# A change to a kernel

A Trainium2 kernel in raw Bass. Each change is traced through the code before it is run; then its result is given, and at the end why.

## The inputs

From the reference program:

~~~python
kernel_name = 'mk_dlrm_tower_d1_rec_r8_ad3c55'
~~~

The reference program's inputs, by name, type and shape:

~~~text
dense_ctx: float32 [2048, 16]
ids: int32 [2048, 39]
tbl_0: float32 [125000, 16]
tbl_1: float32 [1250, 16]
tbl_2: float32 [1250, 16]
tbl_3: float32 [1000, 16]
tbl_4: float32 [12500, 16]
tbl_5: float32 [1250, 16]
tbl_6: float32 [1000, 16]
tbl_7: float32 [125000, 16]
tbl_8: float32 [12500, 16]
tbl_9: float32 [1250, 16]
tbl_10: float32 [12500, 16]
tbl_11: float32 [125000, 16]
tbl_12: float32 [125000, 16]
tbl_13: float32 [12500, 16]
tbl_14: float32 [12500, 16]
tbl_15: float32 [1000, 16]
tbl_16: float32 [125000, 16]
tbl_17: float32 [125000, 16]
tbl_18: float32 [12500, 16]
tbl_19: float32 [125000, 16]
tbl_20: float32 [12500, 16]
tbl_21: float32 [1000, 16]
tbl_22: float32 [125000, 16]
tbl_23: float32 [12500, 16]
tbl_24: float32 [1000, 16]
tbl_25: float32 [1250, 16]
tbl_26: float32 [12500, 16]
tbl_27: float32 [1250, 16]
tbl_28: float32 [125000, 16]
tbl_29: float32 [12500, 16]
tbl_30: float32 [1000, 16]
tbl_31: float32 [12500, 16]
tbl_32: float32 [1250, 16]
tbl_33: float32 [1250, 16]
tbl_34: float32 [1000, 16]
tbl_35: float32 [12500, 16]
tbl_36: float32 [125000, 16]
tbl_37: float32 [1000, 16]
tbl_38: float32 [1000, 16]
W_top1: float32 [272, 512]
b_top1: float32 [512]
W_top2: float32 [512, 256]
b_top2: float32 [256]
W_top3: float32 [256, 1]
L0_rec_w0: float32 [39, 39, 128]
L0_rec_w1: float32 [39, 64, 128]
L0_rec_w2: float32 [39, 64, 128]
L0_rec_b0: float32 [128]
L0_rec_b1: float32 [128]
L0_rec_b2: float32 [128]
~~~

## The kernel

This version passes the check below. Lines that stand in the diff are not repeated here, as marked.

~~~python
from contextlib import ExitStack
import concourse.bass as bass
from concourse import mybir
FP32 = mybir.dt.float32
FP32R = mybir.dt.float32r
I32 = mybir.dt.int32
ALU = mybir.AluOpType
ACT = mybir.ActivationFunctionType
B, F0, D = 2048, 39, 16
S = 128
HALF = S // 2
U1, U2, DENSE = 512, 256, 16
BT = B // 128
DQ = 4
SLOTS = BT * D // DQ
C = DQ * 128
HG, KG = 5, 4
# ... lines 18 to 60 stand in the diff
    if t < 0 or j != SUM_STEP[layer]:
        return None
    c = g - layer - (1 if layer == 2 else 0)
    return c if 0 <= c < SLOTS else None
def sums(t):
# ... lines 66 to 86 stand in the diff
        key = (events, n, j)
        if key not in _known:
            _known[key] = events(PER_IT * n + j)
        return _known[key]
    if isinstance(it, int):
        return at(it)
    assert at(1) > 0
    each = at(2) - at(1)
    assert all(at(n) == at(1) + (n - 1) * each for n in range(2, BT - 1))
    return it * each + (at(1) - each)
# ... lines 97 to 104 stand in the diff
            return ctx.enter_context(nc.sbuf_tensor(name, shape, dt))
        def sem(name):
            return ctx.enter_context(nc.semaphore(name))
        ids_sb = sb("ids_sb", [128, F0], I32)
        emb = sb("emb", [128, F0 * D])
        emb_now = sb("emb_now", [128, 2, F0, D])
        x_t = sb("x_t", [2 * F0, C])
        x_rep = sb("x_rep", [128, 4, HG, C])
        x_rep0 = sb("x_rep0", [128, C])
        x_rot = sb("x_rot", [128, NB0, C])
# ... lines 115 to 143 stand in the diff
        z = [ctx.enter_context(nc.psum_tensor(f"z{n}", [128, C], FP32)) for n in range(3)]
        rep = ctx.enter_context(nc.psum_tensor("rep", [128, 4, C], FP32))
        side = ctx.enter_context(nc.psum_tensor("side", [128, C], FP32))
        stage1 = prod[:, 0:2].rearrange("p r t c -> p (r t c)")[:, 0:KG * HG * S]
        stage2 = prod[:, 2:4].rearrange("p r t c -> p (r t c)")[:, 0:KG * HG * S]
        stage = {1: stage1.rearrange("p (k h s) -> p k h s", k=KG, h=HG),
                 2: stage2.rearrange("p (k h s) -> p k h s", k=KG, h=HG)}
# ... lines 151 to 161 stand in the diff
        ids_in = sem("ids_in")
        gathered = sem("gathered")
        emb_moved = sem("emb_moved")
        x_out = sem("x_out")
# ... lines 166 to 172 stand in the diff
        low_pool = sem("low_pool")
        contracted = sem("contracted")
# ... lines 175 to 181 stand in the diff
        y_free = sem("y_free")
        block = ctx.enter_context(nc.Block())
        def each_iteration(engine, body):
            body(0, range(PER_IT))
# ... lines 186 to 206 stand in the diff
                    rows = scratch[3 * t:3 * t + F0]
                    window = bass.AP(tensor=rows.tensor, offset=rows.offset, ap=[[C, F0], [C, 3], [1, C]])
                    sp.dma_start(x_rot[0:ROWS0, t], window).then_inc(x_in, 16)
# ... lines 210 to 258 stand in the diff
        def _(pool):
            def lookup(f):
                nc.gpsimd.indirect_dma_start(
                    emb[:, f * D:(f + 1) * D], None, tables[f],
# ... lines 263 to 270 stand in the diff
                nc.gpsimd.tensor_tensor(prod_l[:, j % RING, n], prod[:, j % RING, n],
                                        prod_h[:, j % RING, n].bitcast(FP32), ALU.subtract).then_inc(low_pool, 1)
            def add_up(it, j, layer):
                t = absolute(it, j)
                c = column_of(t, layer)
                if c is None:
                    return
                turn = count(sums, it, j)
                pool.wait_ge(layer_read, turn)
                wait(pool, summed, turn - 1)
                nc.gpsimd.tensor_tensor(half_sum[:].rearrange("p a b -> p (a b)"), r[layer][:, 0:256],
                                        r[layer][:, 256:512], ALU.add).then_inc(halved, 1)
                pool.wait_ge(halved, turn)
                if c % 4 == 0:
                    nc.gpsimd.tensor_tensor(acc[layer][:], half_sum[:, 0], half_sum[:, 1], ALU.add).then_inc(summed, 1)
                    return
                nc.gpsimd.tensor_tensor(dim_sum[:], half_sum[:, 0], half_sum[:, 1], ALU.add).then_inc(quartered, 1)
                pool.wait_ge(quartered, count(later_sums, it, j))
                if c % 4 < 3:
                    ins = nc.gpsimd.tensor_tensor(acc[layer][:], acc[layer][:], dim_sum[:], ALU.add)
                else:
# ... lines 292 to 313 stand in the diff
                act.wait_ge(gathered, n * (16 * F0))
                nc.scalar.activation(emb_now[:].rearrange("p a f d -> p a (f d)"),
                                     emb[:].unsqueeze(1).to_broadcast([128, 2, F0 * D]), ACT.Copy).then_inc(emb_moved, 1)
            def x_side(it, n, sides_done):
                wait(act, x_out, n * 16)
                act.wait_ge(side_ready, sides_done)
                nc.scalar.activation(x_t[:], side[0:2 * F0, :], ACT.Copy).then_inc(side_read, 1)
            def top_side(it, n, sides_done):
                act.wait_ge(side_ready, sides_done)
                if n == 0:
                    for m in range(U1 // 128):
                        ins = nc.scalar.activation(h1[:, m], side[:, m * 128:(m + 1) * 128], ACT.Relu,
                                                   bias=bt1_sb[:, m:m + 1])
                elif n == 1:
                    for m in range(U2 // 128):
                        ins = nc.scalar.activation(h2[:, m], side[:, m * 128:(m + 1) * 128], ACT.Relu,
                                                   bias=bt2_sb[:, m:m + 1])
                else:
                    act.wait_ge(y_free, it * 16)
                    ins = nc.scalar.activation(y_sb[:], side[0:1, 0:128], ACT.Copy)
                ins.then_inc(side_read, 1)
            def read_layer(it, j, layer):
                t = absolute(it, j)
# ... lines 337 to 352 stand in the diff
                    g = t // STEPS
                    if j == 3 * STEPS + 1 and (not isinstance(it, int) or it < BT - 1):
# ... lines 355 to 365 stand in the diff
                        nc.scalar.activation(prod_h[:, j % RING, 0:ns], prod[:, j % RING, 0:ns],
                                             ACT.Copy).then_inc(rounded, 1)
            act.wait_ge(w0_sum, 1)
            for i, tile in enumerate(SPLIT0):
                ins = nc.scalar.activation(w0h[:, i], stage0a[:, tile], ACT.Copy)
# ... lines 371 to 377 stand in the diff
            x_side(0, 0, 1)
            each_iteration(act, body)
        @block.vector
        def _(dve):
            def multiply(it, j):
                t = absolute(it, j)
                if not has_chunk(t):
                    return
                g, (layer, first, n, _) = t // STEPS, CHUNKS[j % STEPS]
                dst = prod[:, j % RING, 0:n]
                if layer == 0 and first == 0:
                    dve.wait_ge(x_in, (it * 4 + (g % 4 + 1)) * (16 * X_LOADS))
                if layer == 0:
                    a = x_rep0[:].unsqueeze(1).to_broadcast([128, n, C])
                    b = x_rot[:, first:first + n]
                else:
                    kg, hg = first // HG, first % HG
                    a = x_rep[:, (g - layer) % 4, hg:hg + n]
# ... lines 396 to 434 stand in the diff
            dve.wait_ge(wh_ready, 1)
            for i, tile in enumerate(FULL0):
                nc.vector.tensor_copy(w0f[:, i], stage0a[:, tile])
            for i, tile in enumerate(SPLIT0):
                ins = nc.vector.tensor_tensor(w0l[:, i], stage0a[:, tile], w0h[:, i].bitcast(FP32), ALU.subtract)
# ... lines 440 to 446 stand in the diff
            dve.wait_ge(wl_ready, 3)
            each_iteration(dve, body)
        @block.tensor
        def _(pe):
            def x_side(g, sides_done):
                wait(pe, side_read, sides_done - 1)
                for i in range(DQ):
                    x = emb_now[:, :, :, g % 4 * DQ + i].rearrange("p a f -> p (a f)")
                    ins = nc.tensor.transpose(side[0:2 * F0, i * 128:(i + 1) * 128], x, ident[:])
                ins.then_inc(side_ready, 1)
            def top_side(it, n, sides_done):
# ... lines 458 to 469 stand in the diff
                            ins = nc.tensor.matmul(side[:, m * 128:(m + 1) * 128],
                                                   wt2_sb[:, k, m * 128:(m + 1) * 128], h1[:, k],
                                                   start=(k == 0), stop=(k == U1 // 128 - 1))
                else:
                    for k in range(U2 // 128):
# ... lines 475 to 492 stand in the diff
                    return
                layer, first, n, ns = CHUNKS[j % STEPS]
                k, place = j % STEPS, j % RING
                begin, end = k == FIRST[layer], k == LAST[layer]
                acc_z = z[layer][:]
                if begin:
                    wait(pe, layer_read, count(sums, it, j - k + SUM_STEP[layer] - (0 if layer == 2 else STEPS)))
# ... lines 500 to 506 stand in the diff
                if layer == 0:
# ... lines 508 to 519 stand in the diff
                    if np_ and i == ns - 1:
                        pe.wait_ge(low_pool, count(pool_subs, it, j))
                    ins = nc.tensor.matmul(acc_z, w_high[i], prod_l[:, place, i], start=False,
                                           stop=end and i == ns - 1)
                ins.then_inc(contracted, 1)
# ... lines 525 to 531 stand in the diff
                            pe.wait_ge(emb_moved, it + 2)
# ... lines 533 to 541 stand in the diff
            pe.wait_ge(wl_ready, 3)
            each_iteration(pe, body)
def kernel(**inputs):
    import numpy as np
    import concourse.bacc as bacc
    from concourse.bass_utils import run_bass_kernel_spmd
    def a(name):
        return np.asarray(inputs[name])
    order0 = np.concatenate([np.arange(HALF, S), np.arange(0, HALF)])
# ... lines 551 to 557 stand in the diff
            for h in range(F0):
                k, p = (h + delta) % F0, 3 * h + jj
                if delta <= F0 // 2:
                    w0a[p, tile] = w0[h, k]
                    if delta:
                        w0b[p, tile] = w0[k, h]
    w12 = []
    for name in ("L0_rec_w1", "L0_rec_w2"):
        w = a(name)
# ... lines 567 to 593 stand in the diff
    arrays = {k: np.ascontiguousarray(v) for k, v in arrays.items()}
    nc = bacc.Bacc("TRN2", target_bir_lowering=False, num_devices=1)
    t = {k: nc.dram_tensor(f"in_{k}", v.shape, mybir.dt.from_np(v.dtype), kind="ExternalInput").ap()
# ... lines 597 to 602 stand in the diff
~~~

## The check

Each version is built for the chip and then run in the instruction-level simulator with its race detector on. The run must end, and the outputs must be finite and agree with the reference within bounds. A version can fail by a data race, a semaphore race, a deadlock, NaN or inf, wrong values, a read of memory that it has not written, or a refusal by the build. The simulator fills memory that was never written with NaN and refuses most reads of bytes that still belong to an earlier tile.

## Change 1, to the kernel above

~~~diff
--- before.py
+++ after.py
@@ -18,43 +18,49 @@
 NB0 = 7
 STEPS = 20
 PER_IT = 4 * STEPS
-RING = 4
-LAG = 3
+RING = 5
+LEAD = 3
+COPY_AHEAD = 2
+SPLIT0, FULL0 = (0, 2, 4, 6), (1, 3, 5)
+SPLIT_HG = {1: (0, 1, 3), 2: (0, 1, 3, 4)}
+FULL_HG = {n: tuple(hg for hg in range(HG) if hg not in SPLIT_HG[n]) for n in (1, 2)}
+MAX_SPLIT = 2
+POOL_RESTS = (6, 10, 14, 18)
 CHUNKS = [(0, 0, 2, 1), (0, 2, 2, 1), (0, 4, 2, 1), (0, 6, 1, 1)]
 for _layer in (1, 2):
     for _kg in range(KG):
-        CHUNKS += [(_layer, _kg * HG, 3, 2), (_layer, _kg * HG + 3, 2, 1)]
+        for _hg, _n in ((0, 3), (3, 2)):
+            _split = sum(hg in SPLIT_HG[_layer] for hg in range(_hg, _hg + _n))
+            CHUNKS.append((_layer, _kg * HG + _hg, _n, _split))
 LAST = {0: 3, 1: 11, 2: 19}
 FIRST = {0: 0, 1: 4, 2: 12}
-SPLIT0 = (0, 2, 4, 6)
-FULL0 = (1, 3, 5)
-SPLIT_HG = (0, 1, 3)
-FULL_HG = (2, 4)
-MAX_SPLIT = 2
-SUM_STEP = {0: LAST[0] + LAG + 1, 1: LAST[1] + LAG + 1, 2: LAST[2] + LAG + 1 - STEPS}
-LOOKUP_STEPS = 3 * STEPS
-X_STEP = 3
+SUM_STEP = {0: LAST[0] + RING + 1, 1: LAST[1] + RING + 1, 2: LAST[2] + RING + 1 - STEPS}
+PERIOD_START = -(STEPS - 2)
+LOOKUP_END = 55
+TOP_STEPS = (11, 15, 19)
+TOP_DONE = 2 * STEPS + TOP_STEPS[2]
+X_STEP = 1
 ROWS0 = 3 * F0
 X_ROWS = F0 + 3 * NB0
 X_LOADS = HG + 1 + NB0
-def pool_split(q, j):
-    layer, _, _, ns = CHUNKS[j % STEPS]
-    if layer == 0:
-        return 1
-    if q == 3:
-        return 1
-    return 1 if ns == 1 or j % 4 == 0 else 0
+def pool_split(j):
+    return 0 if j % STEPS in POOL_RESTS else 1
 def has_chunk(t):
     g, layer = t // STEPS, CHUNKS[t % STEPS][0]
     return t >= 0 and layer <= g < SLOTS + layer
 def chunks(t):
     return sum(has_chunk(s) for s in range(t + 1))
-def selections(t):
-    return sum(has_chunk(s) and CHUNKS[s % STEPS][0] > 0 and CHUNKS[s % STEPS][1] % HG == 0 for s in range(t + 1))
+def replica(s):
+    return has_chunk(s) and CHUNKS[s % STEPS][0] > 0 and CHUNKS[s % STEPS][1] % HG == 0
+def replicas(t):
+    return sum(replica(s) for s in range(t + 1))
+def kg_replicas(t, kg):
+    return sum(replica(s) and CHUNKS[s % STEPS][1] // HG == kg for s in range(t + 1))
+replicas_of = [lambda t, kg=kg: kg_replicas(t, kg) for kg in range(KG)]
 def pool_subs(t):
-    return sum(has_chunk(s) and pool_split(s // STEPS % 4, s % STEPS) > 0 for s in range(t + 1))
+    return sum(has_chunk(s) and pool_split(s) > 0 for s in range(t + 1))
 def dve_subs(t):
-    return sum(has_chunk(s) and CHUNKS[s % STEPS][3] > pool_split(s // STEPS % 4, s % STEPS)
+    return sum(has_chunk(s) and CHUNKS[s % STEPS][3] > pool_split(s)
                for s in range(t + 1))
 def column_of(t, layer):
     g, j = t // STEPS, t % STEPS
@@ -66,21 +72,18 @@
     return sum(column_of(s, layer) is not None for s in range(t + 1) for layer in range(3))
 def later_sums(t):
     return sum((column_of(s, layer) or 0) % 4 > 0 for s in range(t + 1) for layer in range(3))
-def lows(t):
-    return sum(column_of(s, layer) is not None for s in range(t + 1) for layer in range(2))
 def side_use(t):
     g, j = t // STEPS, t % STEPS
     if t < 0:
         return None
     if g + 1 < SLOTS and j == X_STEP:
         return "x"
-    if g % 4 == 2 and 1 <= g // 4 <= BT and j in (13, 15, 17):
-        return (j - 13) // 2
+    if g % 4 == 2 and 1 <= g // 4 <= BT and j in TOP_STEPS:
+        return TOP_STEPS.index(j)
     return None
 def sides(t):
     return 1 + sum(side_use(s) is not None for s in range(t + 1))
-TOP_DONE = 2 * STEPS + 17
-N_LOADS = 5 + 4 + 6
+N_LOADS = 5 + len(FULL_HG[1]) + len(FULL_HG[2]) + 5
 _known = {}
 def count(events, it, j):
     def at(n):
@@ -97,8 +100,8 @@
 def wait(engine, sem, value):
     if not isinstance(value, int) or value > 0:
         engine.wait_ge(sem, value)
-def build(nc, ids, tables, dense_t, w0a, w0b, w1, w2, biases, wt1, wt1d, wt2, wt3, bt1, bt2,
-          sel_in, ident_in, out):
+def build(nc, ids, tables, dense_t, w0a, w0b, w1, w2, biases, wt1, wt2, wt3, bt1, bt2,
+          ident_dram, out):
     ctx = ExitStack()
     with ctx:
         def sb(name, shape, dt=FP32):
@@ -115,29 +118,25 @@
         prod = sb("prod", [128, RING, 3, C])
         prod_h = sb("prod_h", [128, RING, MAX_SPLIT, C], FP32R)
         prod_l = sb("prod_l", [128, RING, MAX_SPLIT, C], FP32R)
-        NS = len(SPLIT_HG)
         w0h = sb("w0h", [128, len(SPLIT0), S], FP32R)
         w0l = sb("w0l", [128, len(SPLIT0), S], FP32R)
         w0f = sb("w0f", [128, len(FULL0), S])
-        wh = {n: sb(f"w{n}h", [128, KG, NS, S], FP32R) for n in (1, 2)}
-        wl = {n: sb(f"w{n}l", [128, KG, NS, S], FP32R) for n in (1, 2)}
-        wf = {n: sb(f"w{n}f", [128, KG, HG - NS, S]) for n in (1, 2)}
-        sel = sb("sel", [128, KG, 128], FP32R)
+        wh = {n: sb(f"w{n}h", [128, KG, len(SPLIT_HG[n]), S], FP32R) for n in (1, 2)}
+        wl = {n: sb(f"w{n}l", [128, KG, len(SPLIT_HG[n]), S], FP32R) for n in (1, 2)}
+        wf = {n: sb(f"w{n}f", [128, KG, len(FULL_HG[n]), S]) for n in (1, 2)}
         ident = sb("ident", [128, 128])
         bias = sb("bias", [128, 3])
         r = {n: sb(f"r{n}", [128, C]) for n in range(3)}
-        xk = {n: sb(f"xk{n}", [128, 2, C], FP32R) for n in range(2)}
+        xk_rep = sb("xk_rep", [128, KG, C])
         half_sum = sb("half_sum", [128, 2, 128])
         dim_sum = sb("dim_sum", [128, 128])
         acc = {n: sb(f"acc{n}", [128, 128]) for n in range(3)}
         logits = {n: sb(f"logits{n}", [128, 128]) for n in range(3)}
         wt1_sb = sb("wt1_sb", [128, 3, U1])
-        wt1d_sb = sb("wt1d_sb", [DENSE, U1])
         wt2_sb = sb("wt2_sb", [128, U1 // 128, U2])
         wt3_sb = sb("wt3_sb", [128, U2 // 128])
         bt1_sb = sb("bt1_sb", [128, U1 // 128])
         bt2_sb = sb("bt2_sb", [128, U2 // 128])
-        dense_sb = sb("dense_sb", [DENSE, 128])
         h1 = sb("h1", [128, U1 // 128, 128])
         h2 = sb("h2", [128, U2 // 128, 128])
         y_sb = sb("y_sb", [1, 128])
@@ -151,11 +150,10 @@
         stage0 = x_rep[:, 3].rearrange("p t c -> p (t c)")
         stage0a = stage0[:, 0:NB0 * S].rearrange("p (t s) -> p t s", s=S)
         stage0b = stage0[:, NB0 * S:2 * NB0 * S].rearrange("p (t s) -> p t s", s=S)
-        stage_sel = x_rep[:, 2, 0]
         scratch = nc.dram_tensor("scratch", (X_ROWS, C), FP32, kind="Internal").ap()
-        consts_in = sem("consts_in")
+        scratch_k = {n: nc.dram_tensor(f"scratch_k{n}", (HALF, C), FP32, kind="Internal").ap() for n in range(2)}
+        ident_in = sem("ident_in")
         weights_in = sem("weights_in")
-        sel_ready = sem("sel_ready")
         w0_sum = sem("w0_sum")
         wh_ready = sem("wh_ready")
         wl_ready = sem("wl_ready")
@@ -166,7 +164,7 @@
         x_in = sem("x_in")
         pads = sem("pads")
         dense_in = sem("dense_in")
-        selected = sem("selected")
+        copied = sem("copied")
         multiplied = sem("multiplied")
         rounded = sem("rounded")
         low_dve = sem("low_dve")
@@ -175,7 +173,8 @@
         side_ready = sem("side_ready")
         side_read = sem("side_read")
         layer_read = sem("layer_read")
-        xk_low = sem("xk_low")
+        xk_out = {n: sem(f"xk_out{n}") for n in range(2)}
+        xk_in = [sem(f"xk_in{kg}") for kg in range(KG)]
         summed = sem("summed")
         halved = sem("halved")
         quartered = sem("quartered")
@@ -186,21 +185,20 @@
             with engine.Fori(1, BT - 1) as it:
                 body(it, range(PER_IT))
             body(BT - 1, range(PER_IT))
-            body(BT, range(3 * STEPS))
+            body(BT, range(3 * STEPS + LEAD))
         def absolute(it, j):
             return PER_IT * (it if isinstance(it, int) else 1) + j
         @block.sync
         def _(sp):
             def values(*counts):
                 return [c if isinstance(c, int) else sp.snap(c) for c in counts]
-            def replicate(it, q, g):
-                n = it * 4 + (q + 1)
-                transposed, loaded, products, written = values(
-                    count(sides, it, q * STEPS + X_STEP), n * (16 * X_LOADS),
-                    count(chunks, it, q * STEPS + LAST[0]), n * 16 + 16)
+            def x_to_scratch(it, q):
+                transposed, loaded = values(count(sides, it, q * STEPS + X_STEP), (it * 4 + (q + 1)) * (16 * X_LOADS))
                 sp.wait_ge(side_read, transposed)
                 wait(sp, x_in, loaded)
                 sp.dma_start(scratch, x_t[0:X_ROWS]).then_inc(x_out, 16)
+            def x_replicas(it, q):
+                products, written = values(count(chunks, it, q * STEPS + LAST[0]), (it * 4 + (q + 2)) * 16)
                 wait(sp, multiplied, products)
                 sp.wait_ge(x_out, written)
                 for t in range(NB0):
@@ -210,49 +208,90 @@
                 sp.dma_start(x_rep0[0:ROWS0], scratch[0:F0].unsqueeze(1).to_broadcast([F0, 3, C])).then_inc(x_in, 16)
                 for hg in range(HG):
                     rows = scratch[8 * hg:8 * hg + 8].unsqueeze(0).to_broadcast([16, 8, C])
-                    sp.dma_start(x_rep[:, g, hg], rows).then_inc(x_in, 16)
+                    sp.dma_start(x_rep[:, (q + 1) % 4, hg], rows).then_inc(x_in, 16)
+            def columns_before(it, q, behind):
+                n = it * 4 + (q - behind)
+                return None if isinstance(it, int) and not 0 <= n < SLOTS else n
+            def xk_to_scratch(it, q, layer):
+                if columns_before(it, q, layer) is None:
+                    return
+                read, copies = values(count(sums, it, q * STEPS + SUM_STEP[layer]),
+                                      count(replicas, it, q * STEPS + LAST[layer + 1]))
+                sp.wait_ge(layer_read, read)
+                wait(sp, copied, copies)
+                half = slice(HALF, S) if layer == 0 else slice(0, HALF)
+                sp.dma_start(scratch_k[layer], r[layer][half]).then_inc(xk_out[layer], 16)
+            def xk_replica(it, q, layer, kg):
+                n = columns_before(it, q, layer + 1)
+                if n is None:
+                    return
+                before = FIRST[1] + 2 * kg if layer == 1 else FIRST[2] + 2 * kg - STEPS
+                copies, written = values(count(replicas, it, q * STEPS + before), n * 16 + 16)
+                wait(sp, copied, copies)
+                if kg == 0:
+                    sp.wait_ge(xk_out[layer], written)
+                rows = scratch_k[layer][16 * kg:16 * kg + 16].unsqueeze(1).to_broadcast([16, 8, C])
+                sp.dma_start(xk_rep[:, kg], rows).then_inc(xk_in[kg], 16)
+            def slot(it, q, x=True):
+                xk_replica(it, q, 1, 0)
+                if x:
+                    x_to_scratch(it, q)
+                xk_replica(it, q, 1, 1)
+                if x:
+                    x_replicas(it, q)
+                xk_replica(it, q, 1, 2)
+                xk_replica(it, q, 1, 3)
+                xk_to_scratch(it, q, 0)
+                for kg in range(KG):
+                    xk_replica(it, q + 1, 0, kg)
+                xk_to_scratch(it, q, 1)
             sp.dma_start(ids_sb[:], ids[0:128, :]).then_inc(ids_in, 16)
             sp.dma_start(y_sb[:], dense_t[0:1, 0:128]).then_inc(y_free, 16)
-            sp.dma_start(stage_sel, sel_in).then_inc(consts_in, 16)
-            sp.dma_start(ident[:], ident_in).then_inc(consts_in, 16)
+            sp.dma_start(ident[:], ident_dram).then_inc(ident_in, 16)
             loads = [(stage0a, w0a), (stage0b, w0b),
                      (stage1, w1.rearrange("p k h s -> p (k h s)")), (stage2, w2.rearrange("p k h s -> p (k h s)")),
                      (bias[:], biases)]
             for n, w in ((1, w1), (2, w2)):
-                for i, hg in enumerate(FULL_HG):
+                for i, hg in enumerate(FULL_HG[n]):
                     loads.append((wf[n][:, :, i], w[:, :, hg]))
-            loads += [(wt1_sb[:], wt1), (wt1d_sb[:], wt1d), (wt2_sb[:], wt2), (wt3_sb[:], wt3),
+            loads += [(wt1_sb[:], wt1), (wt2_sb[:], wt2), (wt3_sb[:], wt3),
                       (bt1_sb[:], bt1), (bt2_sb[:], bt2)]
             for dst, src in loads:
                 sp.dma_start(dst, src).then_inc(weights_in, 16)
             assert len(loads) == N_LOADS
-            def next_ids(it):
-                sp.wait_ge(gathered, (it + 1) * (16 * F0))
-                sp.dma_start(ids_sb[:], ids[bass.ds((it + 1) * 128, 128), :]).then_inc(ids_in, 16)
+            def next_ids(n):
+                wait_for, = values(n * (16 * F0) + 16 * F0)
+                sp.wait_ge(gathered, wait_for)
+                sp.dma_start(ids_sb[:], ids[bass.ds((n + 1) * 128, 128), :]).then_inc(ids_in, 16)
             def result(it):
-                sp.wait_ge(side_read, count(sides, it, TOP_DONE - PER_IT))
-                sp.dma_start(dense_sb[:], dense_t[:, bass.ds((it - 1) * 128, 128)]).then_inc(dense_in, 16)
                 sp.wait_ge(side_read, count(sides, it, TOP_DONE))
                 sp.dma_start(out[bass.ds(it - 1, 1), :], y_sb[:]).then_inc(y_free, 16)
+            def dense(it):
+                logits_done, = values(count(sums, it, SUM_STEP[1]))
+                sp.wait_ge(summed, logits_done)
+                sp.dma_start(logits[1][0:DENSE], dense_t[:, bass.ds((it - 1) * 128, 128)]).then_inc(dense_in, 16)
+            def period(n):
+                if not isinstance(n, int) or n < BT - 1:
+                    next_ids(n)
+                for q in range(-1, 3):
+                    slot(n, q)
+                    if q == 1 and (not isinstance(n, int) or n > 0):
+                        dense(n)
+                if not isinstance(n, int) or n > 0:
+                    result(n)
             sp.wait_ge(pads, 1)
-            sp.wait_ge(sel_ready, 1)
             sp.wait_ge(wl_ready, 1)
-            replicate(0, -1, 0)
-            def body(it):
-                last = isinstance(it, int) and it == BT - 1
-                if not last:
-                    next_ids(it)
-                for q in range(3):
-                    replicate(it, q, q + 1)
-                result(it)
-                if not last:
-                    replicate(it, 3, 0)
+            x_to_scratch(0, -1)
+            x_replicas(0, -1)
             next_ids(0)
-            for q in range(4):
-                replicate(0, q, (q + 1) % 4)
-            with sp.Fori(1, BT - 1) as it:
-                body(it)
-            body(BT - 1)
+            for q in range(3):
+                slot(0, q)
+            with sp.Fori(1, BT - 1) as n:
+                period(n)
+            period(BT - 1)
+            slot(BT, -1, False)
+            slot(BT, 0, False)
+            dense(BT)
             result(BT)
             sp.wait_ge(y_free, 16 * (BT + 1))
         @block.gpsimd
@@ -263,8 +302,7 @@
                     bass.IndirectOffsetOnAxis(ids_sb[:, f:f + 1], 0)).then_inc(gathered, 16)
             def low_part(it, j):
                 t = absolute(it, j)
-                q = t // STEPS % 4
-                if not (has_chunk(t) and pool_split(q, j % STEPS)):
+                if not (has_chunk(t) and pool_split(j)):
                     return
                 n = CHUNKS[j % STEPS][3] - 1
                 pool.wait_ge(rounded, count(chunks, it, j))
@@ -292,22 +330,29 @@
                     wait(pool, side_read, count(sides, it, TOP_DONE - (0 if layer == 0 else PER_IT)))
                     ins = nc.gpsimd.tensor_tensor(logits[layer][:], acc[layer][:], dim_sum[:], ALU.add)
                 ins.then_inc(summed, 1)
-            def body(it, steps):
+            def period(it, steps):
+                look_up = not isinstance(it, int) or it < BT - 1
+                spread = LOOKUP_END - steps[0]
+                if look_up:
+                    pool.wait_ge(ids_in, (it + 2) * 16)
+                    pool.wait_ge(emb_moved, it + 1)
                 for j in steps:
-                    look_up = j < LOOKUP_STEPS and (not isinstance(it, int) or it < BT - 1)
-                    if j == 0 and look_up:
-                        pool.wait_ge(ids_in, (it + 2) * 16)
-                        pool.wait_ge(emb_moved, it + 1)
                     low_part(it, j)
-                    if look_up:
-                        for f in range(j * F0 // LOOKUP_STEPS, (j + 1) * F0 // LOOKUP_STEPS):
+                    if look_up and j < LOOKUP_END:
+                        i = j - steps[0]
+                        for f in range(i * F0 // spread, (i + 1) * F0 // spread):
                             lookup(f)
                     for layer in range(3):
-                        add_up(it, j, layer)
+                        add_up(it, j - 1, layer)
             pool.wait_ge(ids_in, 16)
             for f in range(F0):
                 lookup(f)
-            each_iteration(pool, body)
+            end = PER_IT + PERIOD_START
+            period(0, range(end))
+            with pool.Fori(1, BT - 1) as it:
+                period(it, range(PERIOD_START, end))
+            period(BT - 1, range(PERIOD_START, PER_IT))
+            period(BT, range(3 * STEPS))
         @block.scalar
         def _(act):
             def move_lookups(n):
@@ -337,16 +382,21 @@
                 c = column_of(t, layer)
                 if c is None:
                     return
-                act.wait_ge(contracted, count(chunks, it, j - LAG - 1))
+                act.wait_ge(contracted, count(chunks, it, j - RING - 1))
                 wait(act, summed, count(sums, it, j - STEPS))
                 if layer < 2:
-                    wait(act, xk_low, count(lows, it, j - STEPS))
-                ins = nc.scalar.activation(r[layer][:], z[layer][:], ACT.Relu, bias=bias[:, layer:layer + 1])
-                if layer < 2:
-                    p = slice(HALF, S) if layer == 0 else slice(0, HALF)
-                    ins = nc.scalar.activation(xk[layer][p, c % 2], z[layer][p, :], ACT.Relu,
-                                               bias=bias[p, layer:layer + 1])
-                ins.then_inc(layer_read, 1)
+                    wait(act, xk_out[layer], (it * 4 + (t // STEPS % 4 - layer)) * 16)
+                nc.scalar.activation(r[layer][:], z[layer][:], ACT.Relu,
+                                     bias=bias[:, layer:layer + 1]).then_inc(layer_read, 1)
+            def copy_replica(it, j):
+                t = absolute(it, j)
+                if not replica(t):
+                    return
+                layer, first, _, _ = CHUNKS[j % STEPS]
+                kg = first // HG
+                act.wait_ge(xk_in[kg], count(replicas_of[kg], it, j) * 16)
+                wait(act, multiplied, count(chunks, it, j - COPY_AHEAD - 1))
+                nc.scalar.activation(rep[:, kg], xk_rep[:, kg], ACT.Copy).then_inc(copied, 1)
             def body(it, steps):
                 for j in steps:
                     t = absolute(it, j)
@@ -355,11 +405,12 @@
                         move_lookups(it + 2)
                     for layer in range(3):
                         read_layer(it, j, layer)
-                    use = side_use(t)
+                    copy_replica(it, j + COPY_AHEAD)
+                    use = side_use(t - LEAD)
                     if use == "x":
-                        x_side(it, it * 4 + (g % 4 + 1), count(sides, it, j))
+                        x_side(it, it * 4 + (g % 4 + 1), count(sides, it, j - LEAD))
                     elif use is not None:
-                        top_side(it, use, count(sides, it, j))
+                        top_side(it, use, count(sides, it, j - LEAD))
                     if has_chunk(t):
                         ns = CHUNKS[j % STEPS][3]
                         act.wait_ge(multiplied, count(chunks, it, j))
@@ -371,7 +422,7 @@
             ins.then_inc(wh_ready, 1)
             act.wait_ge(weights_in, 16 * N_LOADS)
             for n in (1, 2):
-                for i, hg in enumerate(SPLIT_HG):
+                for i, hg in enumerate(SPLIT_HG[n]):
                     ins = nc.scalar.activation(wh[n][:, :, i], stage[n][:, :, hg], ACT.Copy)
                 ins.then_inc(wh_ready, 1)
             move_lookups(1)
@@ -396,39 +447,26 @@
                     b = rep[:, kg].unsqueeze(1).to_broadcast([128, n, C])
                 wait(dve, contracted, count(chunks, it, j - RING))
                 if layer:
-                    dve.wait_ge(selected, count(selections, it, j))
+                    dve.wait_ge(copied, count(replicas, it, j))
                 nc.vector.tensor_tensor(dst, a, b, ALU.mult).then_inc(multiplied, 1)
             def low_part(it, j):
                 t = absolute(it, j)
                 if not has_chunk(t):
                     return
                 ns = CHUNKS[j % STEPS][3]
-                n = ns - pool_split(t // STEPS % 4, j % STEPS)
+                n = ns - pool_split(j)
                 if n == 0:
                     return
                 dve.wait_ge(rounded, count(chunks, it, j))
                 nc.vector.tensor_tensor(prod_l[:, j % RING, 0:n], prod[:, j % RING, 0:n],
                                         prod_h[:, j % RING, 0:n].bitcast(FP32), ALU.subtract).then_inc(low_dve, 1)
-            def xk_low_part(it, j, layer):
-                t = absolute(it, j)
-                c = column_of(t, layer)
-                if c is None:
-                    return
-                hi, lo = (slice(HALF, S), slice(0, HALF)) if layer == 0 else (slice(0, HALF), slice(HALF, S))
-                dve.wait_ge(layer_read, count(sums, it, j))
-                nc.vector.tensor_tensor(xk[layer][lo, c % 2], r[layer][hi], xk[layer][hi, c % 2].bitcast(FP32),
-                                        ALU.subtract).then_inc(xk_low, 1)
             def body(it, steps):
                 for j in steps:
                     multiply(it, j)
                     low_part(it, j - 1)
-                    for layer in range(2):
-                        xk_low_part(it, j, layer)
             for t in (x_rep0[96:128], x_rot[96:128].rearrange("p t c -> p (t c)")):
                 ins = nc.vector.memset(t, 0.0)
             ins.then_inc(pads, 1)
-            dve.wait_ge(consts_in, 32)
-            nc.vector.tensor_copy(sel[:].rearrange("p t s -> p (t s)"), stage_sel).then_inc(sel_ready, 1)
             dve.wait_ge(weights_in, 16 * N_LOADS)
             nc.vector.tensor_tensor(stage0a, stage0a, stage0b, ALU.add).then_inc(w0_sum, 1)
             dve.wait_ge(w0_sum, 1)
@@ -440,7 +478,7 @@
             ins.then_inc(wl_ready, 1)
             for n in (1, 2):
                 dve.wait_ge(wh_ready, n + 1)
-                for i, hg in enumerate(SPLIT_HG):
+                for i, hg in enumerate(SPLIT_HG[n]):
                     ins = nc.vector.tensor_tensor(wl[n][:, :, i], stage[n][:, :, hg], wh[n][:, :, i].bitcast(FP32),
                                                   ALU.subtract)
                 ins.then_inc(wl_ready, 1)
@@ -458,12 +496,11 @@
                 pe.wait_ge(side_read, sides_done - 1)
                 if n == 0:
                     pe.wait_ge(dense_in, it * 16)
-                    pe.wait_ge(summed, count(sums, it, 2 * STEPS + 12))
+                    pe.wait_ge(summed, count(sums, it, 2 * STEPS + SUM_STEP[2]))
                     for m in range(U1 // 128):
                         o, cols = side[:, m * 128:(m + 1) * 128], slice(m * 128, (m + 1) * 128)
                         for n in range(3):
-                            nc.tensor.matmul(o, wt1_sb[:, n, cols], logits[n][:], start=(n == 0), stop=False)
-                        ins = nc.tensor.matmul(o, wt1d_sb[:, cols], dense_sb[:], start=False, stop=True)
+                            ins = nc.tensor.matmul(o, wt1_sb[:, n, cols], logits[n][:], start=(n == 0), stop=(n == 2))
                 elif n == 1:
                     for m in range(U2 // 128):
                         for k in range(U1 // 128):
@@ -475,18 +512,6 @@
                         ins = nc.tensor.matmul(side[0:1, 0:128], wt3_sb[:, k:k + 1], h2[:, k],
                                                start=(k == 0), stop=(k == U2 // 128 - 1))
                 ins.then_inc(side_ready, 1)
-            def select(it, j):
-                t = absolute(it, j)
-                if not has_chunk(t):
-                    return
-                g, (layer, first, n, _) = t // STEPS, CHUNKS[j % STEPS]
-                if layer and first % HG == 0:
-                    kg = first // HG
-                    if kg == 0:
-                        pe.wait_ge(xk_low, count(lows, it, j - j % STEPS - 1))
-                    wait(pe, multiplied, count(chunks, it, j - 2))
-                    nc.tensor.matmul(rep[:, kg], sel[:, kg], xk[layer - 1][:, (g - layer) % 2],
-                                     start=True, stop=True).then_inc(selected, 1)
             def contract(it, j):
                 t = absolute(it, j)
                 if not has_chunk(t):
@@ -500,7 +525,7 @@
                 pe.wait_ge(multiplied, count(chunks, it, j))
                 kg, hg = first // HG, first % HG
                 for i in range(ns, n):
-                    w = w0f[:, FULL0.index(first + i)] if layer == 0 else wf[layer][:, kg, FULL_HG.index(hg + i)]
+                    w = w0f[:, FULL0.index(first + i)] if layer == 0 else wf[layer][:, kg, FULL_HG[layer].index(hg + i)]
                     nc.tensor.matmul(acc_z, w, prod[:, place, i], start=begin and i == ns, stop=False)
                 begin = begin and n == ns
                 pe.wait_ge(rounded, count(chunks, it, j))
@@ -508,12 +533,12 @@
                     w_high = [w0h[:, SPLIT0.index(first + i)] for i in range(ns)]
                     w_low = [w0l[:, SPLIT0.index(first + i)] for i in range(ns)]
                 else:
-                    w_high = [wh[layer][:, kg, SPLIT_HG.index(hg + i)] for i in range(ns)]
-                    w_low = [wl[layer][:, kg, SPLIT_HG.index(hg + i)] for i in range(ns)]
+                    w_high = [wh[layer][:, kg, SPLIT_HG[layer].index(hg + i)] for i in range(ns)]
+                    w_low = [wl[layer][:, kg, SPLIT_HG[layer].index(hg + i)] for i in range(ns)]
                 for i in range(ns):
                     nc.tensor.matmul(acc_z, w_high[i], prod_h[:, place, i], start=begin and i == 0, stop=False)
                     nc.tensor.matmul(acc_z, w_low[i], prod_h[:, place, i], start=False, stop=False)
-                np_ = pool_split(t // STEPS % 4, k)
+                np_ = pool_split(k)
                 if ns > np_:
                     pe.wait_ge(low_dve, count(dve_subs, it, j))
                 for i in range(ns):
@@ -525,7 +550,6 @@
             def body(it, steps):
                 for j in steps:
                     t = absolute(it, j)
-                    select(it, j)
                     use = side_use(t)
                     if use == "x":
                         if j == 3 * STEPS + X_STEP:
@@ -533,9 +557,8 @@
                         x_side(t // STEPS + 1, count(sides, it, j))
                     elif use is not None:
                         top_side(it, use, count(sides, it, j))
-                    contract(it, j - LAG)
-            pe.wait_ge(consts_in, 32)
-            pe.wait_ge(sel_ready, 1)
+                    contract(it, j)
+            pe.wait_ge(ident_in, 16)
             pe.wait_ge(emb_moved, 1)
             x_side(0, 1)
             pe.wait_ge(weights_in, 16 * N_LOADS)
@@ -551,7 +574,6 @@
     w0 = a("L0_rec_w0")[:, :, order0]
     w0a = np.zeros((128, NB0, S), w0.dtype)
     w0b = np.zeros((128, NB0, S), w0.dtype)
-    sel = np.zeros((128, KG, 128), np.float32)
     for tile in range(NB0):
         for jj in range(3):
             delta = 3 * tile + jj
@@ -567,27 +589,22 @@
         padded = np.zeros((HG * 8, HALF, S), w.dtype)
         padded[:F0] = w
         w12.append(padded.reshape(HG, 8, KG, 16, S).transpose(3, 1, 2, 0, 4).reshape(128, KG, HG, S))
-    for p in range(128):
-        for kg in range(KG):
-            k = 16 * kg + p // 8
-            sel[[k, HALF + k], kg, p] = 1
     wt1 = a("W_top1")
     wt1_layers = np.zeros((128, 3, U1), wt1.dtype)
     wt1_layers[:HALF, 0] = wt1[:HALF]
     wt1_layers[HALF:, 1] = wt1[HALF:S]
     wt1_layers[:, 2] = wt1[S:2 * S]
+    wt1_layers[:DENSE, 1] = wt1[2 * S:]
     arrays = {
         "ids": a("ids"),
         "dense_t": a("dense_ctx").T,
         "w0a": w0a, "w0b": w0b, "w1": w12[0], "w2": w12[1],
         "biases": np.stack([a("L0_rec_b0")[order0], a("L0_rec_b1"), a("L0_rec_b2")], axis=1),
         "wt1": wt1_layers,
-        "wt1d": wt1[2 * S:],
         "wt2": a("W_top2").reshape(U1 // 128, 128, U2).transpose(1, 0, 2),
         "wt3": a("W_top3")[:, 0].reshape(U2 // 128, 128).T,
         "bt1": a("b_top1").reshape(U1 // 128, 128).T,
         "bt2": a("b_top2").reshape(U2 // 128, 128).T,
-        "sel": sel.reshape(128, -1),
         "ident": np.eye(128, dtype=np.float32),
     }
     arrays.update({f"tbl_{f}": a(f"tbl_{f}") for f in range(F0)})
@@ -597,6 +614,6 @@
          for k, v in arrays.items()}
     out = nc.dram_tensor("out", (BT, 128), FP32, kind="ExternalOutput").ap()
     build(nc, t["ids"], [t[f"tbl_{f}"] for f in range(F0)], t["dense_t"], t["w0a"], t["w0b"], t["w1"], t["w2"],
-          t["biases"], t["wt1"], t["wt1d"], t["wt2"], t["wt3"], t["bt1"], t["bt2"], t["sel"], t["ident"], out)
+          t["biases"], t["wt1"], t["wt2"], t["wt3"], t["bt1"], t["bt2"], t["ident"], out)
     r = run_bass_kernel_spmd(nc, [{f"in_{k}": v for k, v in arrays.items()}], core_ids=[0])
     return r.results[0]["out"].reshape(B, 1)
~~~

### Trace

1. Hunks, in order.
- Constants: `RING` 4 to 5, `LAG` gone, `LEAD`, `COPY_AHEAD`, per-layer `SPLIT_HG`/`FULL_HG`, `SUM_STEP` = {0: 9, 1: 17, 2: 5}, `TOP_STEPS`, `X_STEP = 1`, `pool_split`, `replica` counters.
- `side_use`, `N_LOADS`, `build` arguments.
- SBUF: `sel`, `xk`, `wt1d_sb`, `dense_sb` go; `xk_rep` comes; `prod*` grow.
- DRAM `scratch_k`; semaphores `copied`, `xk_out`, `xk_in`, `ident_in`.
- `each_iteration` tail becomes `3 * STEPS + LEAD`.
- SP: `slot`, `period`, `dense`, `xk_to_scratch`, `xk_replica`, a new tail.
- Pool: shifted `period`; sums one step later.
- ACT: `read_layer`, `copy_replica`, sides delayed by `LEAD`.
- DVE: waits on `copied`; the low-part helper for `xk` goes.
- PE: `select` removed, `contract(it, j)`, dense folded into `wt1`.
- Host: `wt1_layers[:DENSE, 1]`.

2. Space, bytes per partition. Up to `x_rot`: 156 + 2496 + 4992 + 2048 + 40960 + 2048 + 14336 = 67036. `prod` 30720, `prod_h` and `prod_l` 20480 each: 138716. `w0*` 5632: 144348. `wh` 14336, `wl` 14336, `wf` 6144: 179164. `ident` 512, `bias` 12, `r` 6144, `xk_rep` 8192: 194024. `half_sum`, `dim_sum`, `acc`, `logits` 4608: 198632. `wt1_sb` 6144, `wt2_sb` 4096, three small ones 32, `h1` 2048, `h2` 1024, `y_sb` 512: 212488. The Trainium skill's SBUF page leaves about 208 KiB, 212992, after the descriptor scratch. It fits by a few hundred bytes; padding of the small tensors adds under 100. Tight, but no overflow shown.

3. Load counts. `FULL_HG[1]` = (2, 4) and `FULL_HG[2]` = (2,), so `loads` has 5 + 3 + 5 = 13 entries; `N_LOADS` = 5 + 2 + 1 + 5 = 13. Layer 2 chunks have splits (2, 2); the second has n = ns = 2, so `begin = begin and n == ns` keeps it right, and the first chunk of a layer still starts on its full tile. Closed.

4. Ring. `multiply` waits `count(chunks, it, j - RING)` on `contracted`, so slot j % 5 was contracted five chunks earlier; 80 is divisible by 5, so `j % RING` stays consistent across trips. Pool uses negative j from -18, and Python's modulo gives the same slots. Closed.

5. `rep` in PSUM. Does ACT overwrite a bank DVE still reads? The copy for step 12 (kg 0, layer 2) waits `count(chunks, it, j - COPY_AHEAD - 1)`, through step 9; the layer 1 readers of kg 0 are steps 4 and 5. For kg 3: step 18 waits through 15, readers 10 and 11. The next slot's step 24 waits through 21, readers 12 and 13. DVE waits `copied`. Different kg are different 2 KiB banks. ACT may write PSUM in FP32. Closed.

6. `scratch_k` and `r`. `xk_to_scratch` for layer 0 waits `layer_read` at step 9 and `copied` through step 11, so all four readers of the previous column have been consumed. ACT rewrites `r[layer]` only after `xk_out` reaches 16 times the column number, that is, after the last store from it landed. `xk_rep[:, kg]` is refilled only after the preceding copy of that kg: `FIRST[1] + 2 * kg` for source layer 1, the previous slot's `12 + 2 * kg` for source layer 0. One DMA per semaphore is in flight. Closed.

7. x path. `x_to_scratch` waits every earlier `x_in` load before overwriting `scratch`; `x_replicas` waits `multiplied` through `LAST[0]` and `x_out`. For (0, -1): `x_out` target 16. For (0, 2): 64, four columns. `x_rep[:, (q + 1) % 4]` last held column g-3, whose layer 2 products lie in slot g-1. Closed.

8. Sides. ACT serves PE sides of steps 1, 11, 15, 19 at 4, 14, 18, 22. PE at step 21 waits `side_read` from ACT step 22; ACT needs chunk 21 multiplied, and DVE then needs only chunk 16 contracted, which PE has passed. Closed.

9. Dense. `logits[1][0:DENSE]` is written after `summed` reaches the layer 1 sum of the first slot of the period, which wrote `logits[1]`. PE waits `dense_in` and the layer 2 sum at step 45. Host rows 0 to 15 of layer 1 hold dense weights and rows 16 to 63 are zero. Closed.

10. Middle SP cycle: can a slot stall? Order: layer 2 replica 0, x, replica 1, x replicas, replicas 2 and 3, `xk_to_scratch` 0, four layer 1 replicas of slot q+1, `xk_to_scratch` 1. The copy of step 12 needs only the first. The next slot's copy of step 4 needs the layer 0 store and a copy of step 12. None of these waits on a later one. Closed in steady state.

11. First slots. `columns_before` returns None for negative columns: slot 0 loads no layer 2 replica, slot 2 loads n = 0. `has_chunk` for layer 2 begins at g = 2. They agree.

12. Last slots. `SLOTS` = 16 * 16 / 4 = 64. `has_chunk` permits layer 2 while `g < SLOTS + layer`, so g = 65 still has layer 2 chunks, for column 63. Which SP call loads those replicas? `xk_replica(it, q, 1, kg)` in `slot(it, q)` has n = it * 4 + q - 2. Column 63 needs it * 4 + q = 65, that is `slot(BT, 1)`.

13. The SP tail is `period(BT - 1)`, `slot(BT, -1, False)`, `slot(BT, 0, False)`, `dense(BT)`, `result(BT)`. `period(BT - 1)` runs `for q in range(-1, 3)`, slots 59 to 62. The two calls are slots 63 and 64, with n = 61 and 62. No call has g = 65. Could another function load it? `xk_replica(it, q + 1, 0, kg)` inside slot 64 is source layer 0 with n = 64, outside 0..63, so it returns. `xk_to_scratch(16, 0, 1)` stores column 63 in `scratch_k[1]`, and nothing reads it.

14. Counts on `xk_in[0]`. Source layer 0: columns 0 to 63, 64 DMAs. Source layer 1: columns 0 to 62, 63 DMAs. Total 127, value 2032. ACT runs `body(BT, range(3 * STEPS + LEAD))`; at j = 30 `copy_replica(it, 32)` has t = 1312, g = 65, step 12, so `replica(t)` holds. `count(replicas_of[0], 16, 32)` = 64 + 64 = 128, and `act.wait_ge(xk_in[kg], ... * 16)` waits for 2048. The semaphore stops at 2032.

15. Consequence. ACT stops at that wait; `copied` never reaches the value DVE needs for the first layer 2 chunk of slot 65, so PE and Pool stop too. SP reaches `result(BT)`, where `side_read` for `TOP_DONE` never comes since ACT serves the sides. No engine can release another.

16. Weighing. The missing replica load is certain on every schedule and ends the run before the last output row. The buffers traced in steps 4 to 9 show no race that would stop it earlier; the narrow SBUF margin is the only rival, and its sum fits. The forecast is a hang in the last block.

Verdict before the run: it deadlocks (chance of passing: 3 in 100).

### Result

The version deadlocked.

~~~text
DeadlockException: Deadlock detected!
simulate(): machine quiescent with 9 timeline(s) still parked — deadlock:
  Core 0: ACT waits for DVE, DVE waits for PE, PE waits for PL, PL waits for ACT.
  The program has branches, so an instruction said to be still to come may never run.
  Core 0: ACT is stuck at I-2149 (Activation, kernel.py:417): multiplied (Sem113) is 52 and must be >= 53. DVE I-3395 (TensorTensor, kernel.py:451) would add 1, but comes 1 instruction after I-3394, where DVE is stuck; 187 more instructions would add to it.
  Core 0: DVE is stuck at I-3394 (EventSemaphore, just before kernel.py:451): contracted (Sem117) is 47 and must be >= 48. PE I-4869 (Matmult, kernel.py:547) would add 1, but PE is stuck at it; 192 more instructions would add to it.
  Core 0: PE is stuck at I-4869 (Matmult, kernel.py:547): low_pool (Sem116) is 39 and must be >= 40. PL I-1103 (TensorTensor, kernel.py:309) adds 1 on each pass of its loop, and PL is stuck in that loop at I-1168; 159 more instructions would add to it.
  Core 0: PL is stuck at I-1168 (TensorTensor, kernel.py:331): side_read (Sem119) is 5 and must be >= 11. ACT I-2207 (Activation, kernel.py:365) would add 1, but comes 23 instructions after I-2149, where ACT is stuck; 15 more instructions would add to it.
  Core 0: SP is stuck at I-299 (EventSemaphore, j
~~~

## Trying a fix

The cut message has Pool parked on `side_read`, 5 against 11; PE lacks `low_pool` 40, DVE `contracted` 48, ACT `multiplied` 53. Pool's wait sits in `add_up`. Column 3 of layer 0 sums at t = 69. The change moved that from it = 0, j = 68 to it = 1, j = -11, but the target stayed `count(sides, it, TOP_DONE)`. That counts through t = 139: 1 + 7 x sides + 3 top sides = 11. The required target is through t = 59, which is 4. Only column 63 (it = 15, j = 69) still needs no subtraction, so the choice must follow `j`, not `layer`; layers 1 and 2 at 17 and 45 keep theirs. Separately, steps 12 to 14 hold: the SP tail lacks `slot(BT, 1, False)`, so it is added.

~~~diff
--- before.py
+++ after.py
@@ -292,4 +292,5 @@
             slot(BT, -1, False)
             slot(BT, 0, False)
+            slot(BT, 1, False)
             dense(BT)
             result(BT)
@@ -328,5 +329,5 @@
                     ins = nc.gpsimd.tensor_tensor(acc[layer][:], acc[layer][:], dim_sum[:], ALU.add)
                 else:
-                    wait(pool, side_read, count(sides, it, TOP_DONE - (0 if layer == 0 else PER_IT)))
+                    wait(pool, side_read, count(sides, it, TOP_DONE - (0 if j > TOP_DONE else PER_IT)))
                     ins = nc.gpsimd.tensor_tensor(logits[layer][:], acc[layer][:], dim_sum[:], ALU.add)
                 ins.then_inc(summed, 1)
~~~

Pool's wait at t = 69 becomes 4, already reached at 5, and grows by 7 a period; it still covers the PE reads of the old logits. The added slot issues only the four layer 2 replicas of column 63, bringing `xk_in[0]` to 2048; its other calls return on columns 64 and 65. `dense(BT)` still precedes what PE needs at step 51. Left-out lines and a hidden race or space limit remain the risk. Chance of passing: 84 in 100.

The patched version passed the check.

The run confirms that both hunks together end the deadlock with right values; the patched version was not run on a chip. The wait now covers the top side that read the old logits, so the patch cures and gives up no part of the change. The added `slot(BT, 1, False)` was not tested alone. One slip: "moved that from it = 0, j = 68" should read j = 67, since the old `SUM_STEP[0]` is 3 + 3 + 1 = 7.

## Why change 1 failed

The rule, from the code and the message: a wait must not need an increment that can come only after the wait itself has passed.

Before the change Pool ran through `each_iteration` with j from 0 to 79, so a layer 0 sum kept its own period and testing `layer == 0` was right. The shifted `period` made the index negative and took that protection away. These are real semaphore waits, so a chip would hang too (not run).

The trace in hindsight. The deadlock was forecast, but by a wrong first cause: steps 12 to 14 decided it on the missing last slot. That fault is real by the code (2032 against 2048); the patched version adds `slot(BT, 1, False)`. The failing run stops long before it, so no run shows it alone, and the stop that step 15 describes, with SP at `result(BT)`, is not the one in this run.

Step 16 is false in "the narrow SBUF margin is the only rival": the Pool wait for 11 is met first. Also false there is "a hang in the last block": it stops around t = 69 to 76, in slot 3. Step 1 listed the shifted Pool `period`, yet no later step counted its `side_read` wait.

The sum of 212488 recounts correctly, and the build's acceptance settles the space doubt. No deciding step rested on left-out lines.

To carry over. When one engine's loop is shifted so that the same step falls in another iteration, recompute every wait target that is counted from the iteration, including one that adds or subtracts no period, at the negative indices as well as in the peeled last period.
